# A change to a kernel

A Trainium2 kernel in raw Bass. Each change is traced through the code before it is run; then its result is given, and at the end why.

## The inputs

From the reference program:

~~~python
kernel_name = 'mk_metaformer_d1_conv_nchw1024_d4a4d3'
~~~

The reference program's inputs, by name, type and shape:

~~~text
x: float32 [1, 1024, 64, 64]
L0_conv_log_A: float32 [64]
L0_conv_dt_w: float32 [1, 64]
L0_conv_dt_b: float32 [1]
L0_conv_ln_w: float32 [64, 64]
L0_conv_ln_b: float32 [64, 64]
L0_ffn_in_proj_w: float32 [4096, 1024]
L0_ffn_conv1d_w: float32 [2048, 1, 4]
L0_ffn_conv1d_bias: float32 [2048]
L0_ffn_x_proj_w: float32 [96, 2048]
L0_ffn_dt_proj_w: float32 [2048, 64]
L0_ffn_dt_proj_bias: float32 [2048]
L0_ffn_A_log: float32 [2048, 16]
L0_ffn_D: float32 [2048]
L0_ffn_conv1d_b_w: float32 [2048, 1, 4]
L0_ffn_conv1d_b_bias: float32 [2048]
L0_ffn_x_proj_b_w: float32 [96, 2048]
L0_ffn_dt_proj_b_w: float32 [2048, 64]
L0_ffn_dt_proj_b_bias: float32 [2048]
L0_ffn_A_b_log: float32 [2048, 16]
L0_ffn_D_b: float32 [2048]
L0_ffn_out_proj_w: float32 [1024, 2048]
~~~

## The kernel

This version passes the check below. Parts that the changes do not touch are left out, as marked.

~~~python
from contextlib import ExitStack
import concourse.bass as bass
from concourse import mybir
F32 = mybir.dt.float32
ALU = mybir.AluOpType
ACT = mybir.ActivationFunctionType
P = 128
C = 1024
HW = 4096
ROW = 64
NT = HW // P
KT = C // P
DI = 2048
DB = DI // P
NS = 16
R = 64
XO = R + 2 * NS
T = 512
NCH = HW // T
TB = T // P
TAPS = 4
HALO = TAPS - 1
G = 4
NG = NS // G
NOUT = 6
# ... lines 26 to 31 left out
LOAD = 16
NPAR = NS + 4
BIAS, BIAS_HIGH, BIAS_LOW, ONE = range(NS, NPAR)
def ds(start, n):
    return bass.ds(start, n)
def hold(eng, sem, value, passed):
    eng.wait_ge(sem, value)
    eng.sem_inc(passed, 1)
class Scope:
# ... lines 41 to 50 left out
    def sb(self, name, shape):
        return self.stack.enter_context(self.nc.sbuf_tensor(f"{self.stage}_{name}", shape, F32))
    def ps(self, name, shape):
        return self.stack.enter_context(self.nc.psum_tensor(f"{self.stage}_{name}", shape, F32))
    def sem(self, name):
        self.sems.append(self.nc.alloc_semaphore(f"{self.stage}_{name}"))
        return self.sems[-1]
    def block(self):
        return self.stack.enter_context(self.nc.Block())
def stage_channel_norm(nc, passed, xn, ident, mean_w, mean_ps, x_d):
    NX = 3
    FULL, LEFT = NT // NX, NT % NX
    with Scope(nc, "n1") as sc:
        xin = sc.sb("xin", [P, NX, KT, P])
        zero = sc.sb("zero", [P, 512])
# ... lines 66 to 97 left out
        def _(pe):
# ... lines 99 to 101 left out
            def transpose(j, i):
                pe.wait_ge(x_loaded[i], (j + 1) * LOAD)
                pe.wait_ge(normalised, j * NX + i + 1)
                for k in range(KT):
                    last = nc.tensor.matmul(xt[:, i, k * P:(k + 1) * P], xin[:, i, k], ident[:], is_transpose=True,
# ... lines 107 to 124 left out
        def _(dve):
            def statistics(j, i):
                dve.wait_ge(transposed, j * NX + i + 1)
                for h in range(2):
                    last = nc.vector.bn_stats(stats[:, i, h], xt[:, i, h * 512:(h + 1) * 512])
# ... lines 130 to 160 left out
def stage_pixel_variance(nc, xn, mean_w, mean_ps, rstd2):
    with Scope(nc, "n2") as sc:
        sq = sc.sb("sq", [P, 2, C])
        zero = sc.sb("zero", [P, 512])
        var_ps = sc.ps("var_ps", [P, C])
        zero_ready, centred, squared = sc.sem("zero_ready"), sc.sem("centred"), sc.sem("squared")
        summed, var_done, chain = sc.sem("summed"), sc.sem("var_done"), sc.sem("chain")
# ... lines 168 to 191 left out
        def _(pe):
# ... lines 193 to 196 left out
            with pe.Fori(0, NT // 2) as j:
                for s in range(2):
                    pe.wait_ge(squared, j * 2 + s + 1)
                    for h in range(2):
                        last = nc.tensor.matmul(var_ps[:, h * 512:(h + 1) * 512], mean_w[:],
                                                sq[:, s, h * 512:(h + 1) * 512], start=False, stop=False)
                    last.then_inc(summed, 1)
            for h in range(2):
                last = nc.tensor.matmul(var_ps[:, h * 512:(h + 1) * 512], zero[:, 0:P], zero[:], start=False, stop=True)
            last.then_inc(var_done, 1)
def stage_channel_scan(nc, passed, xn, ident, rstd2, mv, x_d, lnw_d, lnb_d, dtw_d, dtb_d, loga_d):
    with Scope(nc, "n3") as sc:
# ... lines 209 to 221 left out
        sp_done, decay_done, scan_done = sc.sem("sp_done"), sc.sem("decay_done"), sc.sem("scan_done")
        transposed, added, chain = sc.sem("transposed"), sc.sem("added"), sc.sem("chain")
        achain, setup = sc.sem("achain"), sc.sem("setup")
# ... lines 225 to 255 left out
        def _(dve):
# ... lines 257 to 270 left out
            def scan(j):
# ... lines 272 to 281 left out
                for s in range(2):
                    hold(dve, added, j * 2 + s + 3, passed)
                    for h in range(2):
                        last = nc.vector.bn_stats(stats[:, s, h], xn[:, ds(j * (2 * C) + s * C + h * 512, 512)])
# ... lines 286 to 335 left out
        def _(pe):
            def dt_rows(j, ahead):
                for s in range(2):
# ... lines 339 to 341 left out
                    for h in range(2):
                        last = nc.tensor.matmul(dt_ps[:, s, h * 512:(h + 1) * 512], row_w[:],
                                                xn[:, ds(j * (2 * C) + s * C + h * 512, 512)], start=True, stop=True)
                    last.then_inc(dt_done, 1)
            def transpose(j):
                for s in range(2):
                    pe.wait_ge(x_loaded[s], (j + 1) * LOAD)
                    pe.wait_ge(added, j * 2 + s + 1)
                    for k in range(KT):
                        last = nc.tensor.matmul(xt[:, s, k * P:(k + 1) * P], xin[:, s, k], ident[:], is_transpose=True,
# ... lines 352 to 359 left out
def stage_token_norm(nc, xn, ident, mv, hnT_d, x1T_d, x_pad_d):
    with Scope(nc, "n4") as sc:
# ... lines 362 to 364 left out
        zero = sc.sb("zero", [P, DB * NS])
# ... lines 366 to 398 left out
        def _(act):
# ... lines 400 to 402 left out
            with act.Fori(0, NT // 2) as j:
# ... lines 404 to 409 left out
                for s in range(2):
                    act.wait_ge(hn_t, j * 2 + s + 3)
                    act.wait_ge(hn_stored[s], (j + 1) * LOAD)
                    nc.scalar.activation(hn_out[:, s], hn_ps[:, s], ACT.Copy).then_inc(hn_copied, 1)
        @block.tensor
        def _(pe):
            pe.sem_inc(hn_t, 2)
            pe.sem_inc(x_t, 2)
            with pe.Fori(0, NT // 2) as j:
                for s in range(2):
                    pe.wait_ge(x_moved, j * 2 + s + 1)
                    pe.wait_ge(x_copied, j * 2 + s + 1)
                    for k in range(KT):
                        last = nc.tensor.matmul(x_ps[:, s, k * P:(k + 1) * P], xs[:, s, k * P:(k + 1) * P], ident[:],
                                                is_transpose=True, start=(k % 4 == 0), stop=(k % 4 == 3))
                    last.then_inc(x_t, 1)
                    pe.wait_ge(normed, j * 2 + s + 1)
                    pe.wait_ge(hn_copied, j * 2 + s + 1)
                    for k in range(KT):
                        last = nc.tensor.matmul(hn_ps[:, s, k * P:(k + 1) * P], hn[:, s, k * P:(k + 1) * P], ident[:],
                                                is_transpose=True, start=(k % 4 == 0), stop=(k % 4 == 3))
                    last.then_inc(hn_t, 1)
        @block.sync
        def _(sp):
# ... lines 434 to 437 left out
            for side in (0, HALO + HW):
                sp.dma_start(x_pad_d[:, side:side + HALO].rearrange("(b p) t -> p b t", p=P),
                             zero[:, 0:DB * HALO].rearrange("p (b t) -> p b t", t=HALO)).then_inc(zero_stored, LOAD)
            with sp.Fori(0, NT // 2) as j:
                for s in range(2):
                    sp.wait_ge(x_copied, j * 2 + s + 3)
                    sp.dma_start(x1_v[:, :, ds(j * (2 * P) + s * P, P)],
                                 x_out[:, s].rearrange("p (k t) -> p k t", t=P)).then_inc(x_stored[s], LOAD)
                    sp.wait_ge(hn_copied, j * 2 + s + 3)
                    sp.dma_start(hn_v[:, :, ds(j * (2 * P) + s * P, P)],
                                 hn_out[:, s].rearrange("p (k t) -> p k t", t=P)).then_inc(hn_stored[s], LOAD)
            sp.wait_ge(zero_stored, 2 * LOAD)
            for s in range(2):
# ... lines 451 to 457 stand in the diff
        diag = sc.sb("diag", [P, 2, TAPS, P])
# ... lines 459 to 466 stand in the diff
        convp = sc.sb("convp", [P, 2 * DB, TAPS + 1])
        prm = sc.sb("prm", [P, 2 * DB, NPAR])
        wdt = sc.sb("wdt", [R, 2, P])
        xc = sc.sb("xc", [P, 2, T])
        state = sc.sb("state", [P, 2 * DB * NS])
        v, dt = sc.sb("v", [P, T]), sc.sb("dt", [P, T])
        delta, u, du = (sc.sb(n, [P, 2, T]) for n in ("delta", "u", "du"))
        ud = sc.sb("ud", [P, T])
        w = sc.sb("w", [P, NW, G, T])
# ... lines 476 to 490 stand in the diff
        HALF = NCH * DB
        NU = 2 * HALF
        NA = 2
        NPL = 2
        SCR = 4 * NW - 3
        def back(i):
            return i % NU < HALF
        def direction(i):
            return 1 if back(i) else 0
        def block_of(i):
            return (0 if back(i) else DB) + i % DB
        def t0(chunk):
            return (NCH - 1 - chunk) * T if chunk < NCH else (chunk - NCH) * T
# ... lines 504 to 515 left out
        EARLY = dict(into=(0, 2), diag=1, copy=5, conv=5, xc=8, proj=8)
        LATER = dict(into=(8, 10), diag=6, copy=11, conv=11, xc=12, proj=13)
        def inputs_of(b):
            if b == 0:
                return [(DB, EARLY), (DB + 1, LATER)]
            return [(b + DB + 1, NORMAL)] if b + DB + 1 < NU else []
        def in_steps_of(b):
            if not back(b):
# ... lines 524 to 530 stand in the diff
            return (2 * DB + sum(stores_of(i) for i in range(b + 1))) * LOAD
        block = sc.block()
        @block.sync
        def _(sp):
            def load_win(i):
                src = winx_d if back(i) else winz_d
                sp.dma_start(win[:, i % 2], src[i % DB]).then_inc(win_in[i % 2], LOAD)
            def load_hn(chunk):
                sp.dma_start(hn[:], hnT_d.rearrange("(k p) t -> p k t", p=P)[:, :, ds(t0(chunk), T)]
                             ).then_inc(S["hn_loaded"], LOAD)
            def load_a(a):
                s, db, t = a % 2, a % DB, t0(a // DB)
                if back(a):
                    sp.dma_start(x[:, s, T:T + HALO],
                                 x_pad_d[ds(db * P, P), ds(t + HALO + T, HALO)]).then_inc(a_in[s], LOAD)
                else:
                    sp.dma_start(x[:, s], x_pad_d[ds(db * P, P), ds(t, T + HALO)]).then_inc(a_in[s], LOAD)
                sp.dma_start(wx[:, s], wx_d[direction(a)][db]).then_inc(a_in[s], LOAD)
            def load_p(b):
                sp.dma_start(wdt[:, b % 2], wdt_d[direction(b)][b % DB]).then_inc(p_in[b % 2], LOAD)
                sp.dma_start(xc[:, b % 2], xc_d[b % HALF]).then_inc(p_in[b % 2], LOAD)
            def store_bc(chunk):
                hold(sp, S["proj_copied"], chunk + 1, S["passed"])
                sp.dma_start(bc_d[chunk % NCH], proj[R:XO, :]).then_inc(S["bc_stored"], LOAD)
            def broadcast(chunk, c, g):
# ... lines 556 to 562 left out
                dst, sem = ((bcast_b, b_loaded), (bcast_c, c_loaded))[c]
                k = chunk % NCH
                src = bc_d[k:k + 1, c * NS + g * G:c * NS + (g + 1) * G].rearrange("o n t -> (o n) t")
                sp.dma_start(dst[:, g * G:(g + 1) * G], src.partition_broadcast(P)).then_inc(sem[g], LOAD)
            def store_x(a):
                if back(a):
                    hold(sp, S["in_copied"], a + 3, S["passed"])
                    sp.dma_start(x_pad_d[ds(a % DB * P, P), ds(t0(a // DB) + HALO, T)],
                                 x[:, a % 2, 0:T]).then_inc(S["stored"], LOAD)
# ... lines 572 to 577 stand in the diff
                hold(sp, S["stored"], (a + 1) * 2 * LOAD, S["passed"])
                hold(sp, S["proj_mm"], a + 1, S["passed"])
                load_a(a + 2)
# ... lines 581 to 592 left out
            def unit(b):
                chunk, at = b // DB, b % DB
                more = b + DB < NU
                if at == 0 and b:
                    broadcast(chunk, 1, 2)
                    broadcast(chunk, 1, 3)
                if b + 2 < NU:
                    hold(sp, S["du_done"], b + 1, S["passed"])
                    load_p(b + 2)
# ... lines 602 to 609 stand in the diff
                        broadcast(chunk + 1, 0, g)
                    if not back(b):
                        hold(sp, S["in_mm"], b + 1, S["passed"])
                        load_hn(chunk + 1)
                    broadcast(chunk + 1, 0, 2)
# ... lines 615 to 619 left out
                if at == DB - 1 and more:
                    broadcast(chunk + 1, 1, 0)
                    broadcast(chunk + 1, 0, 3)
                for a, _ in inputs_of(b):
                    store_xc(a)
                if at == DB - 1 and more:
# ... lines 626 to 632 stand in the diff
                    if a + 2 < NU:
                        if back(a + 2):
                            load_win(a + 2)
                        load_a(a + 2)
                if HALF <= b + 2 < NU:
                    load_win(b + 2)
            for d in range(2):
                i = (1 - d) * DB
                sp.dma_start(par[:, i:i + DB], par_d[d].rearrange("u p k -> p u k")).then_inc(S["par_loaded"], LOAD)
                sp.dma_start(convp[:, i:i + DB], convp_d[d].rearrange("u p k -> p u k")).then_inc(S["par_loaded"], LOAD)
# ... lines 643 to 646 left out
            for d in range(2):
                for db in range(DB):
                    i = (1 - d) * DB + db
                    sp.dma_start(skip[:, i:i + 1], skip_d[d][db]).then_inc(S["skip_loaded"], LOAD)
            for j in range(DB // 2):
                for a in (j * 2, j * 2 + 1):
                    if a + 2 < DB:
                        hold(sp, S["in_mm"], a + 1, S["passed"])
                        load_win(a + 2)
                for a in (j * 2, j * 2 + 1):
                    before_scan(a)
# ... lines 658 to 665 stand in the diff
            def dt_matmul(b):
                pe.wait_ge(p_in[b % 2], (b // 2 + 1) * (NPL * LOAD))
                pe.wait_ge(S["proj_copied"], b // DB + 1)
                nc.tensor.matmul(dt_ps[:], wdt[:, b % 2], proj[0:R, :], start=True, stop=True).then_inc(S["dt_mm"], 1)
            def in_proj(s, i0, i1, bank=in_ps[:]):
                for i in range(i0, i1):
                    last = nc.tensor.matmul(bank, win[:, s, i], hn[:, i], start=(i == 0), stop=(i == KT - 1))
                if i1 == KT:
                    last.then_inc(S["in_mm"], 1)
            def convolution(s, rev, bank=dt_ps[:]):
                for i in range(TAPS):
                    at = HALO - i if rev else i
# ... lines 678 to 697 stand in the diff
                    pe.wait_ge(S["in_copied"], j * 2 + s + 3)
                    convolution(s, True, bank=da[:, s])
# ... lines 700 to 706 stand in the diff
                    pe.wait_ge(S["hn_loaded"], (i // DB + 1) * LOAD)
                    pe.wait_ge(S["in_copied"], i + 2)
                    in_proj(i % 2, 0, KT // 2)
                else:
                    in_proj(i % 2, KT // 2, KT)
            def conv_step(a, b):
                pe.wait_ge(S["dt_read"], min(b + 2, NU))
                pe.wait_ge(S["xc_copied"], a + 2)
                pe.wait_ge(S["diag_done"], a * TAPS + TAPS)
                if back(a):
                    pe.wait_ge(S["in_copied"], a + 3)
                else:
                    pe.wait_ge(a_in[a % 2], (a // 2 + 1) * (NA * LOAD))
                convolution(a % 2, back(a))
# ... lines 721 to 732 stand in the diff
                    if n in POOL_AT:
                        i = POOL_AT.index(n)
                        pe.wait_ge(S["hp_done"], b * NP + i + 1 + NP)
                        for tb in range(TB):
                            last = nc.tensor.matmul(yT[:, tb], hp[:, i, tb * P:(tb + 1) * P], ident[:],
                                                    is_transpose=True, start=False, stop=False)
                        last.then_inc(S["hp_used"], 1)
                    early = b + 2 < NU and (b + 2) % DB
                    late = b == 0 or (b + 1) % DB == 0
                    if n == 0 and late and b + 1 < NU:
                        pe.wait_ge(S["dt_read"], b + 1)
                        if b:
                            pe.wait_ge(S["xc_copied"], min(b + DB + 1, NU) + 2)
                        dt_matmul(b + 1)
                    if n == DT_AT and early:
                        pe.wait_ge(S["dt_read"], b + 2)
                        pe.wait_ge(S["xc_copied"], min(b + DB + 2, NU) + 2)
# ... lines 750 to 752 left out
                            in_step(i, when["into"].index(n))
                    for a, when in ins:
                        if n == when["conv"]:
# ... lines 756 to 761 stand in the diff
                            nc.tensor.matmul(yT[:, tb], ud[:, tb * P:(tb + 1) * P], ident[:],
                                             is_transpose=True, start=False, stop=False)
                    if n in VN:
                        i = VN.index(n)
                        pe.wait_ge(S["hc_done"], b * NV + i + 3)
                        if i == 0:
                            pe.wait_ge(S["yT_copied"], b + 1)
                        for tb in range(TB):
                            last = nc.tensor.matmul(yT[:, tb], hc[:, i % NOUT, tb * P:(tb + 1) * P],
                                                    ident[:], is_transpose=True, start=(i == 0 and tb == 0),
                                                    stop=(i == NV - 1 and tb == TB - 1))
                        last.then_inc(S["hc_used"], 1)
            pe.sem_inc(S["hc_used"], NOUT)
# ... lines 775 to 787 stand in the diff
                act.wait_ge(S["dt_mm"], b + 1)
                nc.scalar.activation(dt[:], dt_ps[:], ACT.Identity, bias=decay(b, BIAS)).then_inc(S["dt_read"], 1)
            def exp_step(b):
                act.wait_ge(S["v_done"], b + 1)
                nc.scalar.activation(v[:], v[:], ACT.Exp, bias=decay(b, BIAS_LOW)).then_inc(S["mag_done"], 1)
            def ln_step(b):
                act.wait_ge(S["mag_done"], b + 1)
                nc.scalar.activation(v[:], v[:], ACT.Ln, bias=decay(b, ONE)).then_inc(S["ln_done"], 1)
            def delta_step(b):
                act.wait_ge(S["ln_done"], b + 1)
                if b:
                    act.wait_ge(S["du_done"], b)
                nc.scalar.activation(delta[:, b % 2], v[:], ACT.Identity, bias=decay(b, BIAS_HIGH)
# ... lines 801 to 823 stand in the diff
                                         scale=convp[:, ds(db, 1), i:i + 1].rearrange("p u k -> p (u k)")
                                         ).then_inc(S["diag_done"], 1)
            def save(b, n):
                act.wait_ge(S["scan_done"], b * NS + (n - 1 + SCR))
                unit_, n_ = (b, n - 2) if n >= 2 else (b - 1, NS - 2 + n)
                col = 0 if back(unit_) else T - 1
                nc.scalar.activation(state_of(unit_, n_), h_slot(n_)[:, col:col + 1],
                                     ACT.Copy).then_inc(S["h_saved"], 1)
            def before_scan(j):
                for s in range(2):
                    act.wait_ge(a_in[s], (j + 1) * (NA * LOAD))
# ... lines 835 to 841 stand in the diff
            def unit(b):
                s, nxt, ins = b % 2, b + 1 < NU, inputs_of(b)
                for n in range(NS):
# ... lines 845 to 858 left out
                    if nxt and n == (4 if late else 1):
                        dt_read(b + 1)
                    if nxt and n == (5 if late else 4):
                        exp_step(b + 1)
                    for i, when in in_steps_of(b):
                        if n == when["copy"]:
# ... lines 865 to 876 stand in the diff
                        act.wait_ge(S["yT_copied"], b + 1)
                        nc.scalar.activation(ud[:], u[:, s], ACT.Copy,
                                             scale=skip[:, block_of(b):block_of(b) + 1]).then_inc(S["ud_done"], 1)
                    for a, when in ins:
                        if n == when["xc"]:
# ... lines 882 to 884 left out
            act.sem_inc(S["in_copied"], 2)
# ... lines 886 to 889 left out
            act.wait_ge(S["setup"], 3)
            act.wait_ge(S["par_loaded"], 4 * LOAD)
            nc.scalar.activation(prm[:, :, 0:NS], par[:, :, 1:1 + NS], ACT.Exp).then_inc(S["prm_step"], 1)
            nc.scalar.activation(prm[:, :, BIAS], par[:, :, 0], ACT.Copy).then_inc(S["prm_step"], 1)
            nc.scalar.activation(prm[:, :, BIAS_HIGH], par[:, :, 0], ACT.Relu).then_inc(S["prm_step"], 1)
            act.wait_ge(S["prm_step"], 3)
            nc.scalar.mul(prm[:, :, 0:NS], prm[:, :, 0:NS], -1.0).then_inc(S["prm_step"], 1)
            nc.scalar.activation(prm[:, :, ONE], prm[:, :, BIAS_HIGH], ACT.Exp, scale=-1.0
                                 ).then_inc(S["prm_step"], 1)
            act.wait_ge(S["prm_step"], 6)
# ... lines 900 to 906 stand in the diff
            delta_step(0)
# ... lines 908 to 913 stand in the diff
                hold(pool, S["dt_read"], b + 1, S["passed"])
                nc.gpsimd.tensor_scalar(v[:], dt[:], 1.0, 1e-5, ALU.min, ALU.max).then_inc(S["v_done"], 1)
            def scan_input(b):
                s = b % 2
                pool.wait_ge(p_in[s], (b // 2 + 1) * (NPL * LOAD))
                hold(pool, S["ud_done"], b + 1, S["passed"])
                nc.gpsimd.tensor_scalar(u[:, s], xc[:, s], 10.0, -10.0, ALU.min, ALU.max).then_inc(S["u_done"], 1)
                pool.wait_ge(S["u_done"], b + 1)
                pool.wait_ge(S["delta_done"], b + 1)
                nc.gpsimd.tensor_tensor(du[:, s], delta[:, s], u[:, s], ALU.mult).then_inc(S["du_done"], 1)
            def weigh_b(b, g, single=False):
# ... lines 925 to 927 left out
                pool.wait_ge(S["scan_done"], b * NS + (g * G + G - NW * G + SCR))
                if single:
                    for i in range(G):
                        nc.gpsimd.tensor_tensor(w[:, g, i], du[:, s], bcast_b[:, g * G + i],
                                                ALU.mult).then_inc(S["w_done"], 1)
                else:
                    nc.gpsimd.tensor_tensor(w[:, g], du[:, s].unsqueeze(1).to_broadcast([P, G, T]),
                                            bcast_b[:, g * G:(g + 1) * G], ALU.mult).then_inc(S["w_done"], G)
            def weigh_c(b, i):
                n = PN[i]
                pool.wait_ge(c_loaded[n // G], (b // DB + 1) * LOAD)
                pool.wait_ge(S["scan_done"], b * NS + (n + 1 + SCR))
                pool.wait_ge(S["hp_used"], b * NP + i + 1)
                nc.gpsimd.tensor_tensor(hp[:, i], hs[:, i], bcast_c[:, n], ALU.mult).then_inc(S["hp_done"], 1)
            def unit(b):
# ... lines 943 to 953 left out
                    weigh_b(b + 1, 0)
                weigh_c(b, 3)
# ... lines 956 to 962 stand in the diff
            weigh_b(0, 0, single=True)
            weigh_b(0, 1)
            for b in range(NU):
                unit(b)
        @block.vector
        def _(dve):
            def scan(b, n):
# ... lines 970 to 972 left out
                if n in PN:
                    dve.wait_ge(S["hp_done"], b * NP + PN.index(n) + 1)
                else:
                    dve.wait_ge(S["hc_done"], b * NV + VN.index(n) + 1)
                nc.vector.tensor_tensor_scan(flip(b, h_slot(n)), flip(b, da[:, n % 2]), flip(b, w[:, n // G, n % G]),
                                             state_of(b, n), ALU.mult, ALU.add).then_inc(S["scan_done"], 1)
            def weigh(b, n):
                i = VN.index(n)
                dve.wait_ge(c_loaded[n // G], (b // DB + 1) * LOAD)
                dve.wait_ge(S["scan_done"], b * NS + n + 1 + SCR)
                dve.wait_ge(S["hc_used"], b * NV + i + 1)
                if b + 1 < NU or n < NS - 2:
                    dve.wait_ge(S["h_saved"], b * NS + n + 3)
                nc.vector.tensor_tensor(hc[:, i % NOUT], h_slot(n), bcast_c[:, n], ALU.mult).then_inc(S["hc_done"], 1)
# ... lines 987 to 993 left out
                        weigh(b, n - 1)
                        weigh(b, n)
            dve.sem_inc(S["scan_done"], SCR)
            dve.sem_inc(S["hc_done"], 2)
            nc.vector.memset(yT[:], 0.0).then_inc(S["setup"], 1)
# ... lines 999 to 1031 stand in the diff
                if q2 < KT:
                    prepare(c + 1, 1 - g, q2)
                elif not (isinstance(c, int) and c + 2 == NCH):
                    prepare(c + 2, g, q2 - KT)
                project(c, g, q)
            for q in range(KT):
                prepare(0, 0, q)
            for q in range(ahead):
                prepare(1, 1, q)
            with eng.Fori(0, NCH // 2 - 1) as i:
                for g in range(2):
                    for q in range(KT):
                        step(i * 2 + g, g, q)
            for q in range(KT):
                step(NCH - 2, 0, q)
            for q in range(KT):
                project(NCH - 1, 1, q)
        @block.sync
        def _(sp):
            sp.sem_inc(o_stored[0], LOAD)
            sp.sem_inc(o_stored[1], LOAD)
            def prepare(c, g, q):
# ... lines 1054 to 1063 stand in the diff
                        sp.dma_start(wout[:, i], wout_d[i]).then_inc(w_loaded[i], LOAD)
            def project(c, g, q):
                s = q % 2
                hold(sp, o_done, c * KT + q + 1, passed)
                sp.dma_start(x1[:, s], x1T_d[q * P:(q + 1) * P, ds(c * T, T)]).then_inc(x_loaded[s], LOAD)
                hold(sp, o_done, c * KT + q + 3, passed)
                sp.dma_start(out_d[q * P:(q + 1) * P, ds(c * T, T)], o[:, s]).then_inc(o_stored[s], LOAD)
            chunks(sp, prepare, project, ahead=1)
            for s in range(2):
                sp.wait_ge(o_stored[s], (NCH * KT // 2 + 1) * LOAD)
        @block.gpsimd
        def _(pool):
# ... lines 1076 to 1087 stand in the diff
                for s in range(2):
                    i = slot(q, s)
                    act.wait_ge(y_loaded[i], y_loads(c, q))
                    nc.scalar.activation(sz[:, i], z[:, i], ACT.Silu).then_inc(silu_done, 1)
# ... lines 1092 to 1106 stand in the diff
                    pe.wait_ge(gated, c * DB + DB + NY)
                pe.wait_ge(o_read, c * KT + q + 1)
                for b in range(DB):
# ... lines 1110 to 1116 stand in the diff
            dve.sem_inc(o_read, 2)
            dve.sem_inc(o_done, 2)
            u32 = mybir.dt.uint32
# ... lines 1120 to 1128 stand in the diff
                    hold(dve, o_step, c * (KT * STEPS) + (q * STEPS + step), passed)
                dve.wait_ge(const_ready, 3)
                dve.wait_ge(o_mm, c * KT + q + 1)
                dve.wait_ge(o_stored[s], c * (KT // 2 * LOAD) + (q // 2 + 1) * LOAD)
                nc.vector.tensor_copy(o[:, s], o_ps[:, s]).then_inc(o_read, 1)
                dve.wait_ge(o_read, c * KT + q + 3)
                nc.vector.tensor_tensor(test[:, s], o[:, s], o[:, s], ALU.not_equal).then_inc(o_step, 1)
                after(1)
                nc.vector.copy_predicated(o[:, s], test[:, s].bitcast(u32), zero[:]).then_inc(o_step, 1)
                for step, (op, bound, value) in ((2, (ALU.is_gt, FMAX, one)), (4, (ALU.is_lt, -FMAX, minus))):
                    dve.wait_ge(o_step, c * (KT * STEPS) + (q * STEPS + step))
                    nc.vector.tensor_scalar(test[:, s], o[:, s], bound, None, op).then_inc(o_step, 1)
                    after(step + 1)
                    nc.vector.copy_predicated(o[:, s], test[:, s].bitcast(u32), value[:]).then_inc(o_step, 1)
                dve.wait_ge(o_step, c * (KT * STEPS) + (q * STEPS + STEPS))
                dve.wait_ge(x_loaded[s], c * (KT // 2 * LOAD) + (q // 2 + 1) * LOAD)
                nc.vector.tensor_tensor(o[:, s], o[:, s], x1[:, s], ALU.add).then_inc(o_done, 1)
            chunks(dve, prepare, project)
def metaformer(nc, x, dt_w, dt_b, log_a, ln_w, ln_b, winx, winz, wout, wx, wdt, convp, par, skip, out):
    def scratch(name, shape):
        return nc.dram_tensor(name, shape, F32).ap()
    hnT, x1T = scratch("hnT", (C, HW)), scratch("x1T", (C, HW))
# ... lines 1151 to 1157 stand in the diff
        with Scope(nc, "norm") as sc:
            xn = sc.sb("xn", [P, NT * C])
            mv = sc.sb("mv", [P, NT * 2])
            mean_w = sc.sb("mean_w", [P, P])
            rstd2 = sc.sb("rstd2", [P, C])
            with Scope(nc, "mean") as ms:
                mean_ps = ms.ps("mean_ps", [P, C])
                stage_channel_norm(nc, passed, xn, ident, mean_w, mean_ps, x)
# ... lines 1166 to 1173 stand in the diff
    from concourse.bass_utils import run_bass_kernel_spmd
    g = {n: np.asarray(a) for n, a in inputs.items()}
    def tiles(a, n):
# ... lines 1177 to 1187 left out
        "winx": tiles(win[:DI], DB),
        "winz": tiles(win[DI:], DB),
        "wout": tiles(g["L0_ffn_out_proj_w"], KT),
# ... lines 1191 to 1206 left out
~~~

## The check

Each version is built for the chip and then run in the instruction-level simulator with its race detector on. The run must end, and the outputs must be finite and agree with the reference within bounds. A version can fail by a data race, a semaphore race, a deadlock, NaN or inf, wrong values, a read of memory that it has not written, or a refusal by the build. The simulator fills memory that was never written with NaN and refuses most reads of bytes that still belong to an earlier tile. The race detector takes semaphore waits and drains, with what follows from them, as order. Queue order serves between TensorE's matmuls and transposes, except in the row-tile case below; on another engine it does not order a compute instruction's write after an earlier compute instruction's read, whatever the distance. It also counts as data races, when nothing orders them, two engines on one PSUM bank and 32-partition quadrant, reads included; two matmuls from different row tiles of one tiling mode into one bank and quadrant; and two Pool instructions in which different Q7 cores both read or both write the same 16 partitions, the cores being counted from each operand's start partition. A wait on an engine's compute instruction covers its earlier compute instructions. Most reads of SBUF or PSUM bytes last written under another tensor's name are refused, padding included.

## Change 1, to the kernel above

~~~diff
--- before.py
+++ after.py
@@ -451,7 +451,7 @@
                 sp.wait_ge(x_stored[s], (NT // 2 + 1) * LOAD)
                 sp.wait_ge(hn_stored[s], (NT // 2 + 1) * LOAD)
 def stage_scan(nc, ident, hnT_d, winx_d, winz_d, wx_d, wdt_d, convp_d, par_d, skip_d,
-               x_pad_d, xc_d, z_d, bc_d, yT_d):
+               x_pad_d, xc_d, z_d, bc_d, yT_d, y_d):
     with Scope(nc, "scan") as sc:
         hn = sc.sb("hn", [P, KT, T])
         win = sc.sb("win", [P, 2, KT, P])
@@ -459,8 +459,8 @@
         wx = sc.sb("wx", [P, 2, XO])
         x = sc.sb("x", [P, 2, T + HALO])
         xc_out = sc.sb("xc_out", [P, 2, T])
-        z_out = sc.sb("z_out", [P, 2, T])
-        zero = sc.sb("zero", [P, T])
+        z_out = sc.sb("z_out", [P, T])
+        y_back, y_sum = sc.sb("y_back", [P, TB, P]), sc.sb("y_sum", [P, T])
         proj = sc.sb("proj", [XO, T])
         bcast_b, bcast_c = sc.sb("bcast_b", [P, NS, T]), sc.sb("bcast_c", [P, NS, T])
         par, skip = sc.sb("par", [P, 2 * DB, 1 + NS]), sc.sb("skip", [P, 2 * DB])
@@ -476,15 +476,17 @@
         hc = sc.sb("hc", [P, NOUT, T])
         hs, hp = sc.sb("hs", [P, NP, T]), sc.sb("hp", [P, NP, T])
         y_out = sc.sb("y_out", [P, 2, TB, P])
+        h = sc.sb("h", [P, 2, T])
         da = sc.ps("da", [P, 2, T])
-        h = sc.ps("h", [P, 2, T])
+        y_ps, early_ps = sc.ps("y_ps", [P, T]), sc.ps("early_ps", [P, T])
         yT = sc.ps("yT", [P, TB, P])
         proj_ps = sc.ps("proj_ps", [P, T])
         dt_ps, in_ps = sc.ps("dt_ps", [P, T]), sc.ps("in_ps", [P, T])
         names = ("setup", "hn_loaded", "diag_done", "in_mm", "in_copied", "conv_mm", "xc_copied", "proj_mm",
-                 "proj_closed", "proj_copied", "bc_stored", "dt_mm", "dt_read", "v_done", "mag_done", "ln_done",
+                 "proj_copied", "bc_stored", "dt_mm", "dt_read", "v_done", "mag_done", "ln_done",
                  "delta_done", "par_loaded", "skip_loaded", "prm_step", "u_done", "du_done", "ud_done", "exp_done", "w_done",
-                 "scan_done", "hc_done", "h_saved", "hc_used", "hp_done", "hp_used", "yT_copied", "stored", "passed")
+                 "scan_done", "hc_done", "h_saved", "hc_used", "hp_done", "hp_used", "yT_copied", "y_loaded", "y_mm", "y_copied", "stored",
+                 "passed")
         S = {n: sc.sem(n) for n in names}
         b_loaded, c_loaded = [sc.sem(f"b_loaded{g}") for g in range(NG)], [sc.sem(f"c_loaded{g}") for g in range(NG)]
         a_in, p_in, win_in = ([sc.sem(f"{n}{s}") for s in range(2)] for n in ("a_in", "p_in", "win_in"))
@@ -524,7 +526,7 @@
                 return [(b, NORMAL)]
             return [(a, when) for a, when in inputs_of(b) if back(a)]
         POOL_AT = [5, 8, 11, 14]
-        SKIP, DT_AT = 11, 13
+        SKIP, DT_AT, SUM = 11, 13, 7
         def stores_of(b):
             return 1 + sum(2 if back(a) else 1 for a, _ in inputs_of(b)) + (0 if back(b) else 1)
         def stored_to(b):
@@ -572,6 +574,12 @@
             def store_xc(a):
                 hold(sp, S["xc_copied"], a + 3, S["passed"])
                 sp.dma_start(xc_d[a % HALF], xc_out[:, a % 2]).then_inc(S["stored"], LOAD)
+            def load_y_back(b):
+                i = (2 * NCH - 1 - b // DB) * DB + b % DB
+                sp.dma_start(y_back[:], yT_d[i + 1]).then_inc(S["y_loaded"], LOAD)
+            def store_y(b):
+                hold(sp, S["y_copied"], b - HALF + 1, S["passed"])
+                sp.dma_start(y_d[ds(b % DB * P, P), ds(t0(b // DB), T)], y_sum[:]).then_inc(S["stored"], LOAD)
             def before_scan(a):
                 store_x(a)
                 store_xc(a)
@@ -602,8 +610,8 @@
                 if at == DB - 1 and more:
                     store_bc(chunk + 1)
                 hold(sp, S["yT_copied"], b + 1, S["passed"])
-                sp.dma_start(yT_d[direction(b - 1)][(b - 1) % HALF + 1 if b else 0],
-                             y_out[:, (b + 1) % 2]).then_inc(S["stored"], LOAD)
+                if b <= HALF:
+                    sp.dma_start(yT_d[b], y_out[:, (b + 1) % 2]).then_inc(S["stored"], LOAD)
                 if at == DB - 1 and more:
                     hold(sp, S["bc_stored"], (chunk + 2) * LOAD, S["passed"])
                     for g in range(2):
@@ -626,7 +634,11 @@
                     broadcast(chunk + 1, 1, 1)
                 if not back(b):
                     hold(sp, S["in_copied"], b + 3, S["passed"])
-                    sp.dma_start(z_d[ds(at * P, P), ds(t0(chunk), T)], z_out[:, b % 2]).then_inc(S["stored"], LOAD)
+                    sp.dma_start(z_d[ds(at * P, P), ds(t0(chunk), T)], z_out[:]).then_inc(S["stored"], LOAD)
+                if b > HALF:
+                    store_y(b - 1)
+                if b >= HALF:
+                    load_y_back(b)
                 hold(sp, S["stored"], stored_to(b), S["passed"])
                 for a, _ in inputs_of(b):
                     hold(sp, S["proj_mm"], a + 1, S["passed"])
@@ -658,8 +670,7 @@
             between()
             for b in range(NU):
                 unit(b)
-            hold(sp, S["yT_copied"], NU + 1, S["passed"])
-            sp.dma_start(yT_d[0][HALF], y_out[:, 1]).then_inc(S["stored"], LOAD)
+            store_y(NU - 1)
             hold(sp, S["stored"], stored_to(NU - 1) + LOAD, S["passed"])
         @block.tensor
         def _(pe):
@@ -678,20 +689,26 @@
                     last = nc.tensor.matmul(bank, diag[:, s, i], x[:, s, at:at + T], start=(i == 0),
                                             stop=(i == TAPS - 1))
                 last.then_inc(S["conv_mm"], 1)
-            def project(s):
-                nc.tensor.matmul(proj_ps[0:XO, :], wx[:, s], xc_out[:, s], start=False,
-                                 stop=False).then_inc(S["proj_mm"], 1)
-            def open_projection():
-                nc.tensor.matmul(proj_ps[0:XO, :], zero[:, 0:XO], zero[:], start=True, stop=False)
-            def close_projection():
-                nc.tensor.matmul(proj_ps[0:XO, :], zero[:, 0:XO], zero[:], start=False,
-                                 stop=True).then_inc(S["proj_closed"], 1)
+            def project(a):
+                nc.tensor.matmul(proj_ps[0:XO, :], wx[:, a % 2], xc_out[:, a % 2], start=(a % DB == 0),
+                                 stop=(a % DB == DB - 1)).then_inc(S["proj_mm"], 1)
+            def sum_y(b):
+                pe.wait_ge(S["yT_copied"], b + 2)
+                pe.wait_ge(S["y_copied"], b - HALF)
+                for tb in range(TB):
+                    nc.tensor.matmul(y_ps[:, tb * P:(tb + 1) * P], y_out[:, b % 2, tb], ident[:],
+                                     is_transpose=True, start=(tb == 0), stop=False)
+                pe.wait_ge(S["y_loaded"], (b - HALF + 1) * LOAD)
+                for tb in range(TB):
+                    last = nc.tensor.matmul(y_ps[:, tb * P:(tb + 1) * P], y_back[:, tb], ident[:],
+                                            is_transpose=True, start=False, stop=(tb == TB - 1))
+                last.then_inc(S["y_mm"], 1)
             def before_scan(j):
                 for s in range(2):
                     pe.wait_ge(S["in_copied"], j * 2 + s + 1)
                     pe.wait_ge(win_in[s], (j + 1) * LOAD)
                     pe.wait_ge(S["hn_loaded"], LOAD)
-                    in_proj(s, 0, KT, bank=h[:, s])
+                    in_proj(s, 0, KT, bank=(y_ps[:], early_ps[:])[s])
                 for s in range(2):
                     pe.wait_ge(S["xc_copied"], j * 2 + s + 1)
                     pe.wait_ge(S["diag_done"], j * (2 * TAPS) + s * TAPS + TAPS)
@@ -700,7 +717,7 @@
                 for s in range(2):
                     pe.wait_ge(S["xc_copied"], j * 2 + s + 3)
                     pe.wait_ge(a_in[s], (j + 1) * (NA * LOAD))
-                    project(s)
+                    project(j * 2 + s)
             def in_step(i, half):
                 if half == 0:
                     pe.wait_ge(win_in[i % 2], (i // 2 + 1) * LOAD)
@@ -721,12 +738,9 @@
             def project_step(a):
                 if a % DB == 0:
                     pe.wait_ge(S["proj_copied"], a // DB)
-                    open_projection()
                 pe.wait_ge(S["xc_copied"], a + 3)
                 pe.wait_ge(a_in[a % 2], (a // 2 + 1) * (NA * LOAD))
-                project(a % 2)
-                if a % DB == DB - 1:
-                    close_projection()
+                project(a)
             def unit(b):
                 ins = inputs_of(b)
                 for n in range(NS):
@@ -756,6 +770,8 @@
                             conv_step(a, b)
                         if n == when["proj"]:
                             project_step(a)
+                    if n == SUM and b > HALF:
+                        sum_y(b - 1)
                     if n == SKIP:
                         pe.wait_ge(S["ud_done"], b + 3)
                         for tb in range(TB):
@@ -775,13 +791,12 @@
             pe.sem_inc(S["hp_used"], NP)
             pe.sem_inc(S["conv_mm"], 2)
             pe.wait_ge(S["setup"], 3)
-            open_projection()
-            with pe.Fori(0, DB // 2) as j:
+            for j in range(DB // 2):
                 before_scan(j)
-            close_projection()
             dt_matmul(0)
             for b in range(NU):
                 unit(b)
+            sum_y(NU - 1)
         @block.scalar
         def _(act):
             def dt_read(b):
@@ -801,23 +816,30 @@
                                      ).then_inc(S["delta_done"], 1)
             def in_copy(i):
                 act.wait_ge(S["in_mm"], i + 1)
-                out = x[:, i % 2, 0:T] if back(i) else z_out[:, i % 2]
+                out = x[:, i % 2, 0:T] if back(i) else z_out[:]
                 nc.scalar.activation(out, in_ps[:], ACT.Copy).then_inc(S["in_copied"], 1)
             def xc_copy(s, db, bank=dt_ps[:]):
                 nc.scalar.activation(xc_out[:, s], bank, ACT.Identity,
                                      bias=convp[:, ds(db, 1), TAPS:TAPS + 1].rearrange("p u k -> p (u k)")
                                      ).then_inc(S["xc_copied"], 1)
             def proj_copy(chunk):
-                act.wait_ge(S["proj_closed"], chunk + 1)
+                act.wait_ge(S["proj_mm"], (chunk + 1) * DB)
                 if chunk:
                     act.wait_ge(S["bc_stored"], chunk * LOAD)
                     act.wait_ge(S["dt_mm"], chunk * DB)
                 nc.scalar.activation(proj[:], proj_ps[0:XO, :], ACT.Copy).then_inc(S["proj_copied"], 1)
             def yT_copy(b):
                 if b >= 1:
-                    act.wait_ge(S["stored"], stored_to(b - 1))
+                    act.wait_ge(S["stored"], stored_to(min(b - 1, HALF)))
+                if b >= HALF + 2:
+                    act.wait_ge(S["y_mm"], b - HALF - 1)
                 act.wait_ge(S["hc_used"], (b + 1) * NV + NOUT)
                 nc.scalar.activation(y_out[:, b % 2], yT[:], ACT.Copy).then_inc(S["yT_copied"], 1)
+            def y_copy(b):
+                act.wait_ge(S["y_mm"], b - HALF + 1)
+                if b > HALF:
+                    act.wait_ge(S["stored"], stored_to(b))
+                nc.scalar.activation(y_sum[:], y_ps[:], ACT.Copy).then_inc(S["y_copied"], 1)
             def diagonal(s, db):
                 for i in range(TAPS):
                     nc.scalar.activation(diag[:, s, i], ident[:], ACT.Copy,
@@ -835,7 +857,7 @@
                     act.wait_ge(S["conv_mm"], j * 2 + s + 1)
                     diagonal(s, j * 2 + s)
                     act.wait_ge(S["in_mm"], j * 2 + s + 1)
-                    nc.scalar.activation(x[:, s, 0:T], h[:, s], ACT.Copy).then_inc(S["in_copied"], 1)
+                    nc.scalar.activation(x[:, s, 0:T], (y_ps[:], early_ps[:])[s], ACT.Copy).then_inc(S["in_copied"], 1)
                 for s in range(2):
                     act.wait_ge(S["conv_mm"], j * 2 + s + 3)
                     xc_copy(s, j * 2 + s, da[:, s])
@@ -865,12 +887,14 @@
                             if back(i):
                                 act.wait_ge(a_in[i % 2], (i // 2 + 1) * (NA * LOAD))
                             else:
-                                act.wait_ge(S["stored"], stored_to(b - 2))
+                                act.wait_ge(S["stored"], stored_to(b - 1))
                             in_copy(i)
                     if nxt and n == (7 if late else 5):
                         ln_step(b + 1)
                     if nxt and n == (8 if late else 6):
                         delta_step(b + 1)
+                    if n == 12 and b > HALF:
+                        y_copy(b - 1)
                     if n == 10:
                         act.wait_ge(S["skip_loaded"], 2 * DB * LOAD)
                         act.wait_ge(S["u_done"], b + 1)
@@ -900,7 +924,6 @@
             with act.Fori(0, DB // 2) as j:
                 before_scan(j)
             proj_copy(0)
-            act.wait_ge(S["setup"], 4)
             dt_read(0)
             exp_step(0)
             ln_step(0)
@@ -908,6 +931,7 @@
             for b in range(NU):
                 unit(b)
             yT_copy(NU - 1)
+            y_copy(NU - 1)
         @block.gpsimd
         def _(pool):
             def clip_v(b):
@@ -956,7 +980,6 @@
                 if nxt:
                     weigh_b(b + 1, 1)
             pool.sem_inc(S["hp_done"], NP)
-            nc.gpsimd.memset(zero[:], 0.0).then_inc(S["setup"], 1)
             nc.gpsimd.memset(state[:], 0.0).then_inc(S["setup"], 1)
             clip_v(0)
             scan_input(0)
@@ -999,33 +1022,32 @@
             dve.wait_ge(S["prm_step"], 3)
             nc.vector.tensor_tensor(prm[:, :, BIAS_LOW], prm[:, :, BIAS], prm[:, :, BIAS_HIGH],
                                     ALU.subtract).then_inc(S["prm_step"], 1)
+            nc.vector.memset(h[:], 0.0).then_inc(S["setup"], 1)
             dve.wait_ge(S["setup"], 3)
-            dve.wait_ge(S["proj_copied"], 1)
-            nc.vector.memset(h[:], 0.0).then_inc(S["setup"], 1)
             for b in range(NU):
                 unit(b)
-def stage_out(nc, passed, ident, yf_d, yb_d, z_d, wout_d, x1T_d, out_d):
+def stage_out(nc, passed, y_d, z_d, wout_d, x1T_d, out_d):
     with Scope(nc, "out") as sc:
         wout = sc.sb("wout", [P, KT, DB, P])
         yg = sc.sb("yg", [P, 2, DB, T])
         NY = 4
-        yf, yb = sc.sb("yf", [P, NY, T]), sc.sb("yb", [P, NY, T])
+        y = sc.sb("y", [P, NY, T])
         z, sz = sc.sb("z", [P, NY, T]), sc.sb("sz", [P, NY, T])
         x1 = sc.sb("x1", [P, 2, T])
         o, test = sc.sb("o", [P, 2, T]), sc.sb("test", [P, 2, T])
         zero, one, minus = sc.sb("zero", [P, T]), sc.sb("one", [P, T]), sc.sb("minus", [P, T])
-        yt_ps, o_ps = sc.ps("yt_ps", [P, 2, T]), sc.ps("o_ps", [P, 2, T])
+        o_ps = sc.ps("o_ps", [P, 2, T])
         w_loaded, const_ready = [sc.sem(f"w_loaded{q}") for q in range(KT)], sc.sem("const_ready")
         y_loaded, x_loaded = [sc.sem(f"y_loaded{s}") for s in range(NY)], [sc.sem(f"x_loaded{s}") for s in range(2)]
         o_stored = [sc.sem(f"o_stored{s}") for s in range(2)]
-        summed, silu_done, yt_done, gated = sc.sem("summed"), sc.sem("silu_done"), sc.sem("yt_done"), sc.sem("gated")
+        silu_done, gated = sc.sem("silu_done"), sc.sem("gated")
         o_mm, o_read, o_step, o_done = sc.sem("o_mm"), sc.sem("o_read"), sc.sem("o_step"), sc.sem("o_done")
         STEPS = 6
         block = sc.block()
         def slot(q, s):
             return q % 2 * 2 + s
         def y_loads(c, q):
-            return c * (KT // 2 * 3 * LOAD) + (q // 2 + 1) * 3 * LOAD
+            return c * (KT // 2 * 2 * LOAD) + (q // 2 + 1) * 2 * LOAD
         def chunks(eng, prepare, project, ahead=0):
             def step(c, g, q):
                 q2 = q + ahead
@@ -1054,10 +1076,7 @@
                 for s in range(2):
                     db, i = 2 * q + s, slot(q, s)
                     hold(sp, gated, c * DB + db + 1, passed)
-                    sp.dma_start(yf[:, i], yf_d[ds(c * DB + db + 1, 1)].rearrange("o p t d -> (o p) (t d)")
-                                 ).then_inc(y_loaded[i], LOAD)
-                    sp.dma_start(yb[:, i], yb_d[ds((NCH - 1) * DB + db + 1 - c * DB, 1)]
-                                 .rearrange("o p t d -> (o p) (t d)")).then_inc(y_loaded[i], LOAD)
+                    sp.dma_start(y[:, i], y_d[db * P:(db + 1) * P, ds(c * T, T)]).then_inc(y_loaded[i], LOAD)
                     sp.dma_start(z[:, i], z_d[db * P:(db + 1) * P, ds(c * T, T)]).then_inc(y_loaded[i], LOAD)
                 if isinstance(c, int) and c == 0 and q == KT - 1:
                     for i in range(KT):
@@ -1076,12 +1095,6 @@
             nc.gpsimd.memset(zero[:], 0.0).then_inc(const_ready, 1)
             nc.gpsimd.memset(one[:], 1.0).then_inc(const_ready, 1)
             nc.gpsimd.memset(minus[:], -1.0).then_inc(const_ready, 1)
-            def prepare(c, g, q):
-                for s in range(2):
-                    i = slot(q, s)
-                    pool.wait_ge(y_loaded[i], y_loads(c, q))
-                    nc.gpsimd.tensor_tensor(yf[:, i], yf[:, i], yb[:, i], ALU.add).then_inc(summed, 1)
-            chunks(pool, prepare, lambda c, g, q: None)
         @block.scalar
         def _(act):
             def prepare(c, g, q):
@@ -1092,15 +1105,6 @@
             chunks(act, prepare, lambda c, g, q: None)
         @block.tensor
         def _(pe):
-            def prepare(c, g, q):
-                for s in range(2):
-                    u = 2 * q + s
-                    pe.wait_ge(summed, c * DB + u + 1)
-                    pe.wait_ge(gated, c * DB + u + NY - 1)
-                    for tb in range(TB):
-                        last = nc.tensor.matmul(yt_ps[:, s, tb * P:(tb + 1) * P], yf[:, slot(q, s), tb * P:(tb + 1) * P],
-                                                ident[:], is_transpose=True, start=(tb == 0), stop=(tb == TB - 1))
-                    last.then_inc(yt_done, 1)
             def project(c, g, q):
                 pe.wait_ge(w_loaded[q], LOAD)
                 if q == 0:
@@ -1110,7 +1114,7 @@
                     last = nc.tensor.matmul(o_ps[:, q % 2], wout[:, q, b], yg[:, g, b], start=(b == 0),
                                             stop=(b == DB - 1))
                 last.then_inc(o_mm, 1)
-            chunks(pe, prepare, project)
+            chunks(pe, lambda c, g, q: None, project)
         @block.vector
         def _(dve):
             dve.sem_inc(gated, NY)
@@ -1120,9 +1124,9 @@
             def prepare(c, g, q):
                 for s in range(2):
                     u = 2 * q + s
-                    dve.wait_ge(yt_done, c * DB + u + 1)
+                    dve.wait_ge(y_loaded[slot(q, s)], y_loads(c, q))
                     dve.wait_ge(silu_done, c * DB + u + 1)
-                    nc.vector.tensor_tensor(yg[:, g, u], yt_ps[:, s], sz[:, slot(q, s)], ALU.mult).then_inc(gated, 1)
+                    nc.vector.tensor_tensor(yg[:, g, u], y[:, slot(q, s)], sz[:, slot(q, s)], ALU.mult).then_inc(gated, 1)
             def project(c, g, q):
                 s = q % 2
                 def after(step):
@@ -1151,7 +1155,7 @@
     x_pad, z = scratch("x_pad", (DI, HALO + HW + HALO)), scratch("z", (DI, HW))
     xc = scratch("xc", (NCH * DB, P, T))
     bc = scratch("bc", (NCH, 2 * NS, T))
-    yT = [scratch(f"yT{d}", (NCH * DB + 1, P, TB, P)) for d in range(2)]
+    yT, y = scratch("yT", (NCH * DB + 1, P, TB, P)), scratch("y", (DI, HW))
     with Scope(nc, "all") as top:
         ident = top.sb("ident", [P, P])
         passed = top.sem("passed")
@@ -1166,8 +1170,8 @@
                 stage_pixel_variance(nc, xn, mean_w, mean_ps, rstd2)
             stage_channel_scan(nc, passed, xn, ident, rstd2, mv, x, ln_w, ln_b, dt_w, dt_b, log_a)
             stage_token_norm(nc, xn, ident, mv, hnT, x1T, x_pad)
-        stage_scan(nc, ident, hnT, winx, winz, wx, wdt, convp, par, skip, x_pad, xc, z, bc, yT)
-        stage_out(nc, passed, ident, yT[0], yT[1], z, wout, x1T, out)
+        stage_scan(nc, ident, hnT, winx, winz, wx, wdt, convp, par, skip, x_pad, xc, z, bc, yT, y)
+        stage_out(nc, passed, y, z, wout, x1T, out)
 def kernel(**inputs):
     import numpy as np
     import concourse.bacc as bacc
~~~

### Trace

1. The diff, hunk by hunk.
- `stage_scan` takes `y_d`.
- `z_out` goes from [P, 2, T] to [P, T], `zero` goes, and `y_back` and `y_sum` come.
- `h` moves from PSUM to SBUF. PSUM gains `y_ps` and `early_ps`. Semaphore `proj_closed` goes; `y_loaded`, `y_mm` and `y_copied` come.
- `SUM = 7`. Sync gains `load_y_back` and `store_y`; the yT store runs only for `b <= HALF`.
- PE: `project(a)` carries start/stop, open and close go, `sum_y` comes, and `before_scan` unrolls with banks `y_ps`/`early_ps`.
- ACT: `in_copy`, `proj_copy` and `yT_copy` waits change, `y_copy` comes, and `wait_ge(S["setup"], 4)` goes.
- Pool: the `zero` memset goes with its `setup` increment.
- DVE: the `h` memset moves above `wait_ge(S["setup"], 3)`, and the `proj_copied` wait goes.
- `stage_out`: reads one `y`, with no Pool sum and no PE transposes. DRAM `yT` becomes one tensor, and `y` is new.

2. Space. PSUM: da 2, y_ps 1, early_ps 1, yT 1, proj_ps 1, dt_ps 1, in_ps 1, in all 8 banks. SBUF growth is -2048 -2048 +4096 +4096 = +4096 bytes. `w[:, n // G]` reaches index 3, so NW is taken as 4; with NP = 4 the sum is as follows. hn 16384, win 8192, wx 768, x 4120, xc_out 4096, z_out 2048, y_back and y_sum 4096, proj 2048, bcast 65536, par 2176, skip 128, diag 4096, convp 640, prm 2560, wdt 1024, xc 4096, state 2048, v and dt 4096, delta/u/du 12288, ud 2048, w 32768, hc 12288, hs and hp 16384, y_out 4096, h 4096, ident 512. The total is 212632. The Trainium skill's SBUF page gives about 208 KiB usable, about 212,800. It fits by about 200 bytes, and rounding x up to 32 bytes costs 8.

3. yT indices. Unit 128 gives i = (15 - 8) * 16 + 0 = 112, and it loads `yT_d[113]`. Unit 113 stored unit 112's copy there, for t0 = 0 and block 0. Unit 143 loads index 128, stored in unit 128. Unit 255 gives i = 15 and loads index 16. The shape is 129 entries. Each store is completed by `hold(sp, S["stored"], stored_to(b), ...)` before the load. Closed.

4. Store counts. For b <= 128 there is one yT store, and for b > 128 one `store_y(b - 1)`, so the leading 1 in `stores_of` holds. The last `store_y(NU - 1)` matches `stored_to(NU - 1) + LOAD`. Closed.

5. Is `y_back` overwritten while PE reads it? In unit 129, `store_y(128)` holds y_copied 1. `y_copy(128)` waited y_mm 1, the last matmul of `sum_y(128)`. `load_y_back(129)` is issued after it. `sum_y(128)` waits y_loaded 16, from unit 128. At the end, `sum_y(255)` waits 128 * 16. Closed.

6. Is `y_out` reused too soon? `yT_copy(130)` writes slot 0, last read by `sum_y(128)`; it waits y_mm 130 - 128 - 1 = 1. `yT_copy(129)` writes slot 1, which held unit 127; its store is in unit 128 and the wait is stored_to(128). Closed. `y_sum`: `y_copy(129)` waits stored_to(129), which contains `store_y(128)`. `z_out`: `in_copy(b)` waits stored_to(b - 1), the previous z store. `y_ps`: `sum_y(b)` waits y_copied b - 128 before it overwrites. Closed.

7. Does the sum in `y_ps` hold? The first transpose starts and clears the bank's bits. The other three overwrite their own columns, and the four `y_back` transposes add. The PSUM page excludes only 1- and 2-byte transposes from accumulation, and these are fp32. `project(a)` starts at a % 16 == 0 and stops at 15; `proj_copy(chunk)` waits proj_mm (chunk + 1) * 16. Closed.

8. Does the new chain in a late unit turn round on itself? In unit 129, PE at n = 7 needs yT_copied 130, which its first hc transpose already needs, and a load issued in unit 128. ACT at n = 12 needs that `sum_y`, and sync then stores. What sync loads after `store_y` serves later units. Closed on the printed lines.

9. `setup`, count by count. In the old code Pool gives two (zero, state) and DVE gives one (`memset(yT[:], 0.0)`), which is 3. DVE's h memset makes 4, and ACT waits for 4 later. In the new code Pool gives one (state), DVE yT gives one and DVE h gives one: 3. The total equals every wait for 3. The number is right; the place of the third increment needs a run by hand.

10. DVE start, new order: `nc.vector.memset(yT[:], 0.0).then_inc(S["setup"], 1)`; then `dve.wait_ge(S["prm_step"], 3)`; then the BIAS_LOW subtraction; only then `nc.vector.memset(h[:], 0.0).then_inc(S["setup"], 1)`. So the h increment needs prm_step at 3 first.

11. Who raises prm_step to 3? ACT: `act.wait_ge(S["setup"], 3)`, then `act.wait_ge(S["par_loaded"], 4 * LOAD)`, then the Exp, Copy and Relu activations, each with `.then_inc(S["prm_step"], 1)`. All three stand behind setup 3. The subtraction on DVE raises prm_step too, but it is behind the same wait for 3.

12. Values: Pool's state memset and DVE's yT memset bring setup to 2. ACT waits at 3 with prm_step 0, and DVE waits for prm_step 3 with the h memset behind it. PE stands at its own `pe.wait_ge(S["setup"], 3)`. Nothing moves again.

13. Could an omitted line give a third setup? Lines 886 to 889 on ACT and 643 to 646 on sync are left out. The old count of four printed increments exactly meets the old wait for 4. One more early increment would have let that wait pass without the h memset it was there for. The printed Pool preamble is contiguous, and DVE's yT memset is at line 998 with the prm wait at 999. The old code had no cycle, because zero, state and yT all came ahead of any prm wait. The suspicion does not close.

14. `stage_out`, briefly. There are two loads per slot, and `y_loads` counts 2 * LOAD. DVE waits y_loaded and silu_done before the multiply into `yg`, and sync's reload holds `gated`, which follows both reads. With `yt_ps` gone, no wait on `yt_done` or `summed` remains in the printed lines.

15. Weighing. The buffers, indices and store counts of the new sum close. The start does not: ACT needs the third setup increment before it raises prm_step, and DVE needs prm_step at 3 before it gives that increment. The cycle is met on every schedule, before the first projection, so nothing later is reached. The forecast is a deadlock.

Verdict before the run: it deadlocks (chance of passing: 3 in 100).

### Result

The version deadlocked.

~~~text
DeadlockException: Deadlock detected!
simulate(): machine quiescent with 7 timeline(s) still parked — deadlock:
  Core 0: DVE waits for ACT, ACT waits for DVE.
  The program has branches, so an instruction said to be still to come may never run.
  Core 0: DVE is stuck at I-68571 (TensorTensor, kernel.py:1023): scan_prm_step (Sem119) is 0 and must be >= 3. ACT I-37847 (Activation, kernel.py:916) would add 1, but comes 1 instruction after I-37846, where ACT is stuck; 5 more instructions would add to it.
  Core 0: ACT is stuck at I-37846 (EventSemaphore, just before kernel.py:916): scan_setup (Sem101) is 2 and must be >= 3. DVE I-68572 (Memset, kernel.py:1025) would add 1, but comes 1 instruction after I-68571, where DVE is stuck.
  Core 0: SP is stuck at I-1333 (EventSemaphore, just before kernel.py:539): scan_in_mm (Sem104) is 0 and must be >= 1. PE I-7516 (Matmult, kernel.py:683) would add 1, but comes 9 instructions after I-7507, where PE is stuck; 255 more instructions would add to it.
  Core 0: PE is stuck at I-7507 (EventSemaphore, just before kernel.py:683): scan_setup (Sem101) is 2 and must be >= 3. DVE I-68572 (Memset, kernel.py:1025) would add 1, but comes 1 instruction after I-68571, where DVE is stuck.
  Core 0: PL is stuck at I-57811 (EventSemaphore, just before kernel.py:939): scan_dt_read (Sem112) is 0 and must be >= 1. ACT I-37958 (Activation, kernel.py:804) would add 1, but comes 38 instructions after I-37846, where ACT is stuck; 255 more instructions would add to it.
~~~

## Trying a fix

Steps 10 to 12 found it: DVE at I-68571 waits for scan_prm_step 3 and sees 0; ACT at I-37846 waits for scan_setup 3 and sees 2. The third increment is the h memset, I-68572, which belongs before DVE's prm_step wait.

~~~diff
--- before.py
+++ after.py
@@ -1020,8 +1020,8 @@
             dve.sem_inc(S["hc_done"], 2)
             nc.vector.memset(yT[:], 0.0).then_inc(S["setup"], 1)
+            nc.vector.memset(h[:], 0.0).then_inc(S["setup"], 1)
             dve.wait_ge(S["prm_step"], 3)
             nc.vector.tensor_tensor(prm[:, :, BIAS_LOW], prm[:, :, BIAS], prm[:, :, BIAS_HIGH],
                                     ALU.subtract).then_inc(S["prm_step"], 1)
-            nc.vector.memset(h[:], 0.0).then_inc(S["setup"], 1)
             dve.wait_ge(S["setup"], 3)
             for b in range(NU):
~~~

Pool's state memset and DVE's two memsets now bring `setup` to 3 with no printed wait on `prm_step` ahead of them, so ACT, PE and DVE pass. `h` now lies in SBUF and shares no bank with the early projections, and the later `setup` wait still covers its memset before the scans. No count or space changes. The main risk is a second fault in the new sum, which the deadlock hid; its printed waits appear to close. Chance of passing: 86 in 100.

The patched version passed the check.

The pass confirms that the start-up cycle is gone and that no fault in the new sum shows in the simulator; the patched version was not run on a chip. The patch cures the fault: it moves one memset and drops no wait, buffer or part of the change. The BIAS_LOW subtraction now stands behind the `h` memset in DVE's stream.

## Why change 1 failed

The deciding rule comes from the code: an engine's stream cannot pass its own wait, so an increment placed behind a wait cannot help the engine that has to satisfy that wait until it has done so.

Before the change, Pool's `zero` and `state` memsets and DVE's `yT` memset supplied the first three `setup` increments ahead of any `prm_step` wait. The `h` memset was only a later fourth.

A chip would hang too, since the Trainium skill's hang page names unsatisfiable semaphore waits as a cause; not run there.

The trace in hindsight. Steps 9 to 12 decided it and hold: the total matched the waits, and running the order by hand showed the cycle that the message prints. The SBUF sum recounts to 212632 bytes, about 200 below the usable space of about 212,800, but step 2 rests on NW taken as 4 and NP as 4, whose lines are not printed. Step 13 weighed left-out lines on ACT and sync; the message settles that they give no third increment before the stall. The simulator pass of the patched version bears out the conclusions of steps 2 to 8 and 14 for the simulator: the space, the `y_ps` sum, the store counts and the buffer reuse. It settles nothing about a chip. The trace named no second fault, and the run showed none.

To carry over. When a change removes one increment of a start-up semaphore and lets another take its place, check not only that the total meets the wait but that no increment which the wait needs stands behind a wait that the waiting engine satisfies, directly or through other engines, only after its own wait.
